# A change to a kernel

A Trainium2 kernel in raw Bass. Each change is traced through the code before it is run; then its result is given, and at the end why.

## The inputs

From the reference program:

~~~python
kernel_name = 'mk_dlrm_tower_d1_rec_r8_1dcc26'
~~~

The reference program's inputs, by name, type and shape:

~~~text
dense_ctx: float32 [512, 16]
ids: int32 [512, 32]
tbl_0: float32 [12500, 256]
tbl_1: float32 [1250, 256]
tbl_2: float32 [12500, 256]
tbl_3: float32 [1000, 256]
tbl_4: float32 [12500, 256]
tbl_5: float32 [1250, 256]
tbl_6: float32 [1250, 256]
tbl_7: float32 [1250, 256]
tbl_8: float32 [1250, 256]
tbl_9: float32 [12500, 256]
tbl_10: float32 [12500, 256]
tbl_11: float32 [1250, 256]
tbl_12: float32 [1000, 256]
tbl_13: float32 [1000, 256]
tbl_14: float32 [1250, 256]
tbl_15: float32 [1250, 256]
tbl_16: float32 [12500, 256]
tbl_17: float32 [12500, 256]
tbl_18: float32 [1250, 256]
tbl_19: float32 [1000, 256]
tbl_20: float32 [12500, 256]
tbl_21: float32 [1250, 256]
tbl_22: float32 [1250, 256]
tbl_23: float32 [1250, 256]
tbl_24: float32 [1000, 256]
tbl_25: float32 [1250, 256]
tbl_26: float32 [1250, 256]
tbl_27: float32 [1250, 256]
tbl_28: float32 [1000, 256]
tbl_29: float32 [1000, 256]
tbl_30: float32 [1000, 256]
tbl_31: float32 [1250, 256]
W_top1: float32 [512, 512]
b_top1: float32 [512]
W_top2: float32 [512, 256]
b_top2: float32 [256]
W_top3: float32 [256, 1]
~~~

## The kernel

This version passes the check below.

~~~python
from contextlib import ExitStack
import concourse.bass as bass
import numpy as np
from concourse import mybir
F32 = mybir.dt.float32
I32 = mybir.dt.int32
ALU = mybir.AluOpType
ACT = mybir.ActivationFunctionType
P = 128
B = 512
F = 32
D = 256
KD = D // P
CTX = 16
H1, H2 = 512, 256
KH1, KH2 = H1 // P, H2 // P
J = P // F
TILES = B // J
UNIT = 8
UNITS = TILES // UNIT
GRAM_PAIRS = TILES // 2
RING = 8
XT_RING = 8
S = F // 2
Q = 4
MM = S // Q
N = 128
WARM = 14
FIRST = 4
BATCHES = 4
BT = TILES // BATCHES
HOT = (1, 2)
LAST = BATCHES - 1
HOT_ROWS = (1000, 1000, 1000, 1250)
HF = len(HOT_ROWS)
HOT_FIELD = F - HF
CHUNKS = [-(-r // P) for r in HOT_ROWS]
CHUNK_AT = [sum(CHUNKS[:f]) for f in range(HF)]
MOST = max(CHUNKS)
def chunk_rows(f, c):
    return min(P, HOT_ROWS[f] - P * c)
A = 4
GATHERS = HOT_FIELD // A
PAIR = [p for b in range(BATCHES)
        for p in ([(b, v, i) for v in range(2) for i in range(GATHERS)] if b in HOT
                  else [(b, t) for t in range(BT // 2)])]
PAIRS = len(PAIR)
LAST_PAIR = PAIRS - 1
PLAIN = [p for p in range(PAIRS) if PAIR[p][0] not in HOT]
def gram_of(p):
    b, t = PAIR[p]
    return BT // 2 * b + t
def pairs_before(q):
    b, t = divmod(q, BT // 2)
    return PAIR.index((b, t // UNIT, GATHERS - 1) if b in HOT else (b, t)) + 1
GRAMS = []
for step in range(PAIRS):
    at = sum(map(len, GRAMS))
    due = [q for q in range(at, GRAM_PAIRS) if pairs_before(q) <= step]
    GRAMS.append(due[:2] if len(due) >= UNIT or (len(due) > 1 and PAIR[step][0] not in HOT) else due[:1])
STEP = {q: step for step in range(PAIRS) for q in GRAMS[step]}
ENDED = [[q // 4 for q in GRAMS[step] if q % 4 == 3] for step in range(PAIRS)]
TURN = []
for b in range(LAST):
    step = STEP[BT // 2 * b + BT // 2 - 1] + 2
    while max(map(len, GRAMS[step:step + 4])) > 1:
        step += 1
    TURN.append(step)
SHARE = 22
HOT_FROM = 6
def passes(step):
    layers = [{4: 16, 5: 4}.get(step - t, 10 if 0 <= step - t < 4 else 0) for t in TURN]
    return 4 + 8 * len(GRAMS[step]) + sum(layers)
HOT_LIST = [(HF * h + f, k, c) for h in range(len(HOT)) for f in range(HF) for k in range(KD) for c in range(CHUNKS[f])]
HOTS, at = [], 0
for step in range(PAIRS):
    many = max(0, (SHARE - passes(step)) // 2) if step >= HOT_FROM else 0
    HOTS.append(HOT_LIST[at:at + many])
    at += len(HOTS[-1])
HOT_BEGINS = {f: min(s for s in range(PAIRS) if any(x[0] == f for x in HOTS[s])) for f in range(HF * len(HOT))}
HOT_ENDS = {f: max(s for s in range(PAIRS) if any(x[0] == f for x in HOTS[s])) for f in range(HF * len(HOT))}
LAST_UNIT = UNITS - 1
CELLS = [(j, q) for j in range(J) for q in range(Q)]
DVE_CELLS, ACT_CELLS = CELLS[:9], CELLS[9:]
LAST_CELLS = [CELLS[:7], CELLS[7:13], CELLS[13:]]
LANE = np.arange(F)[:, None]
SLOT = np.arange(S)[None, :]
TAKES_UPPER = np.where(LANE < S, LANE >= SLOT, LANE - S < SLOT)
def samples(batch):
    return slice(batch * N, (batch + 1) * N)
def dlrm_tower(nc, table, ids, eye, takes_upper, ctx_t, w1z, w1c, b1, w2, b2, w3, y):
    with ExitStack() as stack:
        def sbuf(name, shape, dt=F32):
            return stack.enter_context(nc.sbuf_tensor(name, shape, dt))
        def psum(name, shape):
            return stack.enter_context(nc.psum_tensor(name, shape, F32))
        def sem(name):
            return stack.enter_context(nc.semaphore(name))
        ids_sb = sbuf("ids_sb", [P, B // J + 1], I32)
        row_number = sbuf("row_number", [P, B // J], I32)
        rows = sbuf("rows", [P, RING, D])
        identity = sbuf("identity", [P, P])
        b1_sb = sbuf("b1_sb", [P, KH1])
        b2_sb = sbuf("b2_sb", [P, KH2])
        w3_sb = sbuf("w3_sb", [P, KH2])
        upper_sb = sbuf("upper_sb", [P, UNIT, S], I32)
        row_number_t = sbuf("row_number_t", [P, len(HOT), F], I32)
        hot_number = sbuf("hot_number", [P, len(HOT), J, GATHERS], I32)
        ids_bc = sbuf("ids_bc", [P, J, HF, B // J + 1], I32)
        table_row = sbuf("table_row", [P, MOST], I32)
        hot_table = sbuf("hot_table", [P, sum(CHUNKS), D])
        one_hot = sbuf("one_hot", [P, 2, MOST, J, F])
        hot_xt = sbuf("hot_xt", [P, len(HOT), J, KD, F, F])
        xt = sbuf("xt", [P, XT_RING, 2, KD, P])
        slots = sbuf("slots", [P, 2, UNIT, F])
        z = sbuf("z", [P, MM, B])
        ctx_sb = sbuf("ctx_sb", [P, B])
        w1c_sb = sbuf("w1c_sb", [P, H1])
        w1z_sb = sbuf("w1z_sb", [P, MM, H1])
        w2_sb = sbuf("w2_sb", [P, KH1, H2])
        h1_sb = sbuf("h1_sb", [P, KH1, N])
        h2_sb = sbuf("h2_sb", [P, KH2, N])
        y_sb = sbuf("y_sb", [1, B])
        xt_ps = [psum(f"xt_ps{i}", [P, 2, KD, P]) for i in range(2)]
        gram_ps = [psum(f"gram_ps{i}", [P, UNIT, J, F]) for i in range(2)]
        mlp_ps = psum("mlp_ps", [P, 4, N])
        hot_ps = psum("hot_ps", [P, 2, J, KD, F])
        ids_loaded = sem("ids_loaded")
        identity_loaded = sem("identity_loaded")
        upper_loaded = sem("upper_loaded")
        ctx_loaded = sem("ctx_loaded")
        ctx_cleared = sem("ctx_cleared")
        w1_loaded = sem("w1_loaded")
        b1_loaded = sem("b1_loaded")
        b2_loaded = sem("b2_loaded")
        w3_loaded = sem("w3_loaded")
        w2_loaded = sem("w2_loaded")
        ids_bc_loaded = sem("ids_bc_loaded")
        hot_loaded = [sem(f"hot_table{f}_loaded") for f in range(HF)]
        table_rows = sem("table_rows")
        one_hot_ready = sem("one_hot_ready")
        hot_done = sem("hot_fields_done")
        hot_copied = sem("hot_field_pairs_copied")
        turned = sem("row_numbers_turned")
        hot_numbered = sem("hot_numbered")
        numbered = sem("numbered")
        rows_landed = [sem(f"rows_landed{i}") for i in range(RING)]
        transposed = sem("pairs_transposed")
        xt_ready = [sem("xt_even_ready"), sem("xt_odd_ready")]
        last_xt_ready = [sem("xt_126_ready"), sem("xt_127_ready")]
        gram_ready = sem("gram_pairs_ready")
        blocks_ready = sem("blocks_ready")
        last_blocks_ready = sem("last_blocks_ready")
        slots_ready = sem("slots_ready")
        z_dve = sem("z_dve")
        z_act = sem("z_act")
        z_pool = sem("z_pool")
        h1_done = sem("h1_done")
        h1_ready = sem("h1_ready")
        h2_done = sem("h2_done")
        h2_ready = sem("h2_ready")
        y_done = sem("y_done")
        y_ready = sem("y_ready")
        y_stored = sem("y_stored")
        def h1_ps(batch, n):
            if batch == LAST and n < 2:
                return xt_ps[n][:, 0, 0, :]
            if batch == LAST:
                return gram_ps[0][:, UNIT // 2 * (n - 2)].rearrange("p j f -> p (j f)")
            return mlp_ps[:, n % 2, :]
        def tile_ps(n):
            if n == 2 * PAIRS - 1:
                return hot_ps[:, 0].rearrange("p j k f -> p (j k f)").rearrange("p (k s) -> p k s", k=KD)
            return xt_ps[n // 2 % 2][:, n % 2]
        def product_ps(t):
            if t >= TILES - 2:
                return mlp_ps[:, t % 2, :]
            return gram_ps[t // UNIT % 2][:, t % UNIT].rearrange("p j f -> p (j f)")
        def h2_ps(batch, n):
            if batch == LAST and n == 1:
                return hot_ps[:, 0].rearrange("p j k f -> p (j k f)")[:, 0:N]
            return mlp_ps[:, 2 + n, :]
        def y_ps(batch):
            return mlp_ps[0:1, 0, :]
        def hot_place(pair):
            h, f = divmod(2 * pair, HF)
            return hot_xt[:, h, :, :, :, HOT_FIELD + f:HOT_FIELD + f + 2].rearrange("p j k s f -> p f (j k) s")
        block = stack.enter_context(nc.Block())
        @block.sync
        def _(sp):
            sp.dma_start(ids_sb[:], ids).then_inc(ids_loaded, 16)
            sp.dma_start(identity[:], eye).then_inc(identity_loaded, 16)
            def load_table(f):
                at = table.shape[0] - sum(HOT_ROWS[f:])
                full = HOT_ROWS[f] // P
                held = hot_table[:, CHUNK_AT[f]:CHUNK_AT[f + 1] if f + 1 < HF else sum(CHUNKS), :]
                sp.dma_start(held[:, 0:full, :], table[at:at + P * full, :].rearrange("(c p) d -> p c d", p=P)
                             ).then_inc(hot_loaded[f], 16)
                sp.dma_start(held[0:chunk_rows(f, full), full, :], table[at + P * full:at + HOT_ROWS[f], :]
                             ).then_inc(hot_loaded[f], 16)
            sp.wait_ge(transposed, 1)
            sp.dma_start(upper_sb[:], takes_upper).then_inc(upper_loaded, 16)
            sp.dma_start(ids_bc[:], ids.rearrange("(j f) t -> j f t", f=F)[None, :, HOT_FIELD:F, :]
                         .broadcast_to(ids_bc.shape)).then_inc(ids_bc_loaded, 16)
            load_table(0)
            sp.wait_ge(transposed, 3)
            load_table(1)
            sp.wait_ge(ctx_cleared, 1)
            sp.dma_start(ctx_sb[0:CTX, :], ctx_t).then_inc(ctx_loaded, 16)
            sp.dma_start(w1c_sb[0:CTX, :], w1c).then_inc(ctx_loaded, 16)
            sp.wait_ge(transposed, 6)
            load_table(2)
            sp.dma_start(w1z_sb[:], w1z).then_inc(w1_loaded, 16)
            sp.wait_ge(transposed, 9)
            load_table(3)
            sp.dma_start(b1_sb[:], b1).then_inc(b1_loaded, 16)
            sp.dma_start(w2_sb[:], w2.rearrange("(k p) n -> p k n", p=P)).then_inc(w2_loaded, 16)
            sp.dma_start(b2_sb[:], b2).then_inc(b2_loaded, 16)
            sp.dma_start(w3_sb[:], w3).then_inc(w3_loaded, 16)
            sp.wait_ge(y_ready, LAST + 1)
            sp.dma_start(y.rearrange("b o -> o b"), y_sb[:]).then_inc(y_stored, 16)
            sp.wait_ge(y_stored, 16)
        def spread(engine, copy, cells, done, u):
            engine.wait_ge(slots_ready, u + 1 if u < LAST_UNIT else u + 2)
            b, v = divmod(u, BT // UNIT)
            for j, q in cells:
                held = slots[F * j:F * j + F, u % 2, :, 0:S].rearrange("p g (m q) -> p m g q", q=Q)
                if b in HOT:
                    to = z[F * q:F * q + F, :, samples(b)].rearrange("p m (g j v) -> p m g j v", j=J, v=J)[:, :, :, j, v]
                else:
                    to = z[F * q:F * q + F].rearrange("p m (g j) -> p m g j", j=J)[:, :, UNIT * u:UNIT * (u + 1), j]
                last = copy(to, held[:, :, :, q])
            last.then_inc(done, 1)
        @block.gpsimd
        def _(pool):
            nc.gpsimd.iota(table_row[:], [[P, MOST]], base=0, channel_multiplier=1).then_inc(table_rows, 1)
            def gather(n, numbers):
                nc.gpsimd.indirect_dma_start(
                    rows[:, n % RING, :], None, table, bass.IndirectOffsetOnAxis(ap=numbers, axis=0),
                ).then_inc(rows_landed[n % RING], 16)
            for p in range(PAIRS):
                if p in (0, FIRST // 2):
                    pool.wait_ge(numbered, 1 if p == 0 else 2)
                if p >= RING // 2:
                    pool.wait_ge(transposed, p - RING // 2 + 1)
                b = PAIR[p][0]
                if b in HOT:
                    pool.wait_ge(hot_numbered, 1)
                for n in range(2):
                    if b in HOT:
                        v, i = PAIR[p][1:]
                        gather(2 * p + n, hot_number[:, HOT.index(b), 2 * v + n, i:i + 1])
                    else:
                        t = BT * b + 2 * PAIR[p][1] + n
                        gather(2 * p + n, row_number[:, t:t + 1])
            pool.wait_ge(transposed, PAIRS + 1)
            spread(pool, nc.gpsimd.tensor_copy, CELLS, z_pool, LAST_UNIT - 1)
            spread(pool, nc.gpsimd.tensor_copy, LAST_CELLS[2], z_pool, LAST_UNIT)
        def copy_pair(engine, copy, p):
            engine.wait_ge(transposed, p + 1)
            if PAIR[p][0] in HOT:
                b, v, i = PAIR[p]
                to = hot_xt[:, HOT.index(b), 2 * v:2 * v + 2, :, :, A * i:A * (i + 1)].rearrange("p j k s a -> p (j k) a s")
                held = xt_ps[p % 2][:].rearrange("p n k (a s) -> p (n k) a s", a=A)
                copy(to, held).then_inc(xt_ready[p % 2], 1)
                return
            place = PLAIN.index(p)
            if place >= XT_RING:
                engine.wait_ge(gram_ready, gram_of(PLAIN[place - XT_RING]) + 1)
            copy(xt[:, place % XT_RING], xt_ps[p % 2][:]).then_inc(xt_ready[p % 2], 1)
        LAST_PLACE = len(PLAIN) - 1
        def copy_last(engine, copy, i):
            engine.wait_ge(gram_ready, gram_of(PLAIN[LAST_PLACE - XT_RING]) + 1)
            engine.wait_ge(transposed, LAST_PAIR + 1 + i)
            copy(xt[:, LAST_PLACE % XT_RING, i], tile_ps(2 * LAST_PAIR + i)).then_inc(last_xt_ready[i], 1)
        def take_blocks(engine, copy, quadrants, u, tiles, pairs, done):
            engine.wait_ge(gram_ready, pairs)
            if u >= 2:
                engine.wait_ge(z_dve, u - 1)
                engine.wait_ge(z_act, u - 1)
            for j in quadrants:
                held = gram_ps[u % 2][F * j:F * j + F, tiles, j, :]
                if pairs == GRAM_PAIRS:
                    held = mlp_ps[F * j:F * j + F, 0:2, :].rearrange("p g (j f) -> p g j f", j=J)[:, :, j, :]
                last = copy(slots[F * j:F * j + F, u % 2, tiles, :], held)
            last.then_inc(done, 1)
        ALL, FIRST_SIX, LAST_TWO = slice(0, UNIT), slice(0, UNIT - 2), slice(UNIT - 2, UNIT)
        @block.vector
        def _(dve):
            def take_upper(u, tiles, taken, times):
                dve.wait_ge(upper_loaded, 16)
                dve.wait_ge(taken, times)
                nc.vector.copy_predicated(slots[:, u % 2, tiles, 0:S], upper_sb[:, tiles, :],
                                          slots[:, u % 2, tiles, S:F]).then_inc(slots_ready, 1)
            def relu2(batch, n):
                dve.wait_ge(b2_loaded, 16)
                dve.wait_ge(h2_done, batch * KH2 + (n + 1 if batch == LAST else KH2))
                nc.vector.tensor_scalar(h2_sb[:, n, 0:N], h2_ps(batch, n), b2_sb[:, n:n + 1], 0.0,
                                        ALU.add, ALU.max).then_inc(h2_ready, 1)
            def keep_y(batch):
                dve.wait_ge(y_done, batch + 1)
                nc.vector.tensor_copy(y_sb[0:1, samples(batch)], y_ps(batch)).then_inc(y_ready, 1)
            def unit(u):
                take_blocks(dve, nc.vector.tensor_copy, (0, 1), u, ALL, UNIT // 2 * (u + 1), blocks_ready)
                take_upper(u, ALL, blocks_ready, 2 * (u + 1))
                if u < LAST_UNIT - 1:
                    spread(dve, nc.vector.tensor_copy, DVE_CELLS, z_dve, u)
            dve.wait_ge(ids_loaded, 16)
            for tiles in (slice(0, FIRST), slice(FIRST, TILES)):
                some = ids_sb[:, tiles]
                nc.vector.tensor_tensor(row_number[:, tiles], some, ids_sb[:, TILES:TILES + 1].broadcast_to(some.shape),
                                        ALU.add).then_inc(numbered, 1)
            nc.vector.memset(ctx_sb[:], 0.0)
            nc.vector.memset(w1c_sb[:], 0.0).then_inc(ctx_cleared, 1)
            dve.wait_ge(numbered, 2)
            for h, b in enumerate(HOT):
                done = nc.vector.transpose(row_number_t[:, h, :], row_number[:, BT * b:BT * (b + 1)])
            done.then_inc(turned, 1)
            dve.wait_ge(turned, 1)
            for a in range(A):
                for j in range(J):
                    done = nc.vector.tensor_copy(hot_number[F * a:F * a + F, :, j, :],
                                                 row_number_t[F * j:F * j + F, :, a:HOT_FIELD:A])
            done.then_inc(hot_numbered, 1)
            def mark(field):
                h, f = divmod(field, HF)
                c = CHUNKS[f]
                if field == 0:
                    dve.wait_ge(ids_bc_loaded, 16)
                    dve.wait_ge(table_rows, 1)
                if field >= 2:
                    dve.wait_ge(hot_done, field - 1)
                to = one_hot[:, field % 2, 0:c]
                number = ids_bc[:, :, f, BT * HOT[h]:BT * (HOT[h] + 1)]
                nc.vector.tensor_tensor(to, number[:, None].broadcast_to(to.shape),
                                        table_row[:, 0:c, None, None].broadcast_to(to.shape),
                                        ALU.is_equal).then_inc(one_hot_ready, 1)
            for p in range(LAST_PAIR):
                if p % 2 == 0:
                    copy_pair(dve, nc.vector.tensor_copy, p)
                for u in ENDED[p]:
                    unit(u)
                for field in HOT_BEGINS:
                    if p == (HOT_ENDS[field - 2] + 1 if field >= 2 else HOT_FROM - 2):
                        mark(field)
                for batch in range(LAST):
                    if p == TURN[batch] + KH1:
                        for n in range(KH2):
                            relu2(batch, n)
                    if p == TURN[batch] + KH1 + 1:
                        keep_y(batch)
            copy_last(dve, nc.vector.tensor_copy, 1)
            take_blocks(dve, nc.vector.tensor_copy, (0, 1), LAST_UNIT, FIRST_SIX, GRAM_PAIRS - 1, blocks_ready)
            take_upper(LAST_UNIT, FIRST_SIX, blocks_ready, 2 * UNITS)
            take_blocks(dve, nc.vector.tensor_copy, (0, 1), LAST_UNIT, LAST_TWO, GRAM_PAIRS, last_blocks_ready)
            take_upper(LAST_UNIT, LAST_TWO, last_blocks_ready, 2)
            spread(dve, nc.vector.tensor_copy, LAST_CELLS[0], z_dve, LAST_UNIT)
            for n in range(KH2):
                relu2(LAST, n)
            keep_y(LAST)
        @block.scalar
        def _(act):
            def relu1(batch, n):
                act.wait_ge(b1_loaded, 16)
                act.wait_ge(h1_done, batch * KH1 + (n + 1))
                nc.scalar.activation(h1_sb[:, n, 0:N], h1_ps(batch, n), ACT.Relu,
                                     bias=b1_sb[:, n:n + 1]).then_inc(h1_ready, 1)
            def copy_hot(pair):
                act.wait_ge(hot_done, 2 * (pair + 1))
                nc.scalar.copy(hot_place(pair), hot_ps[:].rearrange("p f j k s -> p f (j k) s")).then_inc(hot_copied, 1)
            for p in range(LAST_PAIR):
                for pair in range(HF * len(HOT) // 2):
                    if p == HOT_ENDS[2 * pair + 1] + 1:
                        copy_hot(pair)
                for u in ENDED[p]:
                    take_blocks(act, nc.scalar.copy, (2, 3), u, ALL, UNIT // 2 * (u + 1), blocks_ready)
                if p % 2 == 1:
                    copy_pair(act, nc.scalar.copy, p)
                for u in ENDED[p - 1] if p else []:
                    if u < LAST_UNIT - 1:
                        spread(act, nc.scalar.copy, ACT_CELLS, z_act, u)
                for batch in range(LAST):
                    if TURN[batch] <= p < TURN[batch] + KH1:
                        relu1(batch, p - TURN[batch])
            copy_last(act, nc.scalar.copy, 0)
            take_blocks(act, nc.scalar.copy, (2, 3), LAST_UNIT, FIRST_SIX, GRAM_PAIRS - 1, blocks_ready)
            take_blocks(act, nc.scalar.copy, (2, 3), LAST_UNIT, LAST_TWO, GRAM_PAIRS, last_blocks_ready)
            spread(act, nc.scalar.copy, LAST_CELLS[1], z_act, LAST_UNIT)
            for n in range(KH1):
                relu1(LAST, n)
        @block.tensor
        def _(pe):
            def transpose(n):
                pe.wait_ge(rows_landed[n % RING], 16 * (n // RING + 1))
                for k in range(KD):
                    done = nc.tensor.transpose(tile_ps(n)[:, k, :], rows[:, n % RING, k * P:(k + 1) * P], identity[:])
                return done
            def transposes(p):
                if p >= 2:
                    pe.wait_ge(xt_ready[p % 2], p // 2)
                transpose(2 * p)
                transpose(2 * p + 1).then_inc(transposed, 1)
            def last_transposes():
                pe.wait_ge(xt_ready[1], LAST_PAIR // 2)
                transpose(2 * LAST_PAIR).then_inc(transposed, 1)
                pe.wait_ge(hot_copied, HF * len(HOT) // 2)
                transpose(2 * LAST_PAIR + 1).then_inc(transposed, 1)
            def product(t):
                b, rest = divmod(t, BT)
                for k in range(KD):
                    if b in HOT:
                        v, g = divmod(rest, UNIT)
                        x = hot_xt[:, HOT.index(b), v, k, J * g:J * (g + 1), :].rearrange("p s f -> p (s f)")
                    else:
                        x = xt[:, PLAIN.index(PAIR.index((b, rest // 2))) % XT_RING, t % 2, k, :]
                    done = nc.tensor.matmul(product_ps(t), x, x, start=(k == 0), stop=(k == KD - 1))
                return done
            def hot(field, k, c):
                h, f = divmod(field, HF)
                if k == 0 and c == 0:
                    if h == 0:
                        pe.wait_ge(hot_loaded[f], 32)
                    pe.wait_ge(one_hot_ready, field + 1)
                    if field >= 2 and field % 2 == 0:
                        pe.wait_ge(hot_copied, field // 2)
                r = chunk_rows(f, c)
                done = nc.tensor.matmul(hot_ps[:, field % 2, :, k, :], hot_table[0:r, CHUNK_AT[f] + c, k * P:(k + 1) * P],
                                        one_hot[0:r, field % 2, c], start=(c == 0), stop=(c == CHUNKS[f] - 1))
                if k == KD - 1 and c == CHUNKS[f] - 1:
                    done.then_inc(hot_done, 1)
            def gram(q):
                u = q // 4
                last = pairs_before(q) - 1
                if q // (BT // 2) in HOT:
                    if q % UNIT == 0:
                        pe.wait_ge(xt_ready[0], last // 2 + 1)
                        pe.wait_ge(xt_ready[1], (last + 1) // 2)
                        pe.wait_ge(hot_copied, HF // 2 * (HOT.index(q // (BT // 2)) + 1))
                else:
                    pe.wait_ge(xt_ready[last % 2], last // 2 + 1)
                if q % 4 == 0 and u >= 2:
                    pe.wait_ge(blocks_ready, 2 * (u - 1))
                product(2 * q)
                product(2 * q + 1).then_inc(gram_ready, 1)
            def last_gram():
                pe.wait_ge(y_ready, LAST)
                pe.wait_ge(last_xt_ready[0], 1)
                product(TILES - 2)
                pe.wait_ge(last_xt_ready[1], 1)
                product(TILES - 1).then_inc(gram_ready, 1)
            def context(batch, n):
                pe.wait_ge(ctx_loaded, 32)
                if batch and n == 0:
                    pe.wait_ge(y_ready, batch)
                nc.tensor.matmul(h1_ps(batch, n), w1c_sb[:, n * P:(n + 1) * P], ctx_sb[:, samples(batch)],
                                 start=True, stop=False)
            def z_complete(batch):
                pe.wait_ge(w1_loaded, 16)
                units = BT // UNIT * (batch + 1) - (batch == LAST)
                pe.wait_ge(z_dve, units)
                pe.wait_ge(z_act, units)
                if batch == LAST:
                    pe.wait_ge(z_pool, 2)
            def layer1(batch, n):
                for m in range(MM):
                    done = nc.tensor.matmul(h1_ps(batch, n), w1z_sb[:, m, n * P:(n + 1) * P], z[:, m, samples(batch)],
                                            start=False, stop=(m == MM - 1))
                done.then_inc(h1_done, 1)
            def layer2(batch, n, chunks):
                pe.wait_ge(w2_loaded, 16)
                for k in chunks:
                    pe.wait_ge(h1_ready, batch * KH1 + (k + 1))
                    last = nc.tensor.matmul(h2_ps(batch, n), w2_sb[:, k, n * P:(n + 1) * P],
                                            h1_sb[:, k, 0:N], start=(k == 0), stop=(k == KH1 - 1))
                    if k == KH1 - 1:
                        last.then_inc(h2_done, 1)
            def layer3(batch):
                pe.wait_ge(w3_loaded, 16)
                for k in range(KH2):
                    pe.wait_ge(h2_ready, batch * KH2 + (k + 1 if batch == LAST else KH2))
                    last = nc.tensor.matmul(y_ps(batch), w3_sb[:, k:k + 1], h2_sb[:, k, 0:N], start=(k == 0),
                                            stop=(k == KH2 - 1))
                last.then_inc(y_done, 1)
            pe.wait_ge(identity_loaded, 16)
            for p in range(LAST_PAIR):
                transposes(p)
                if p == LAST_PAIR - 1:
                    last_transposes()
                for q in GRAMS[p]:
                    gram(q)
                for batch in range(LAST):
                    n = p - TURN[batch]
                    if 0 <= n < KH1:
                        if n == 0:
                            z_complete(batch)
                        if n:
                            pe.wait_ge(h1_ready, batch * KH1 + n)
                        context(batch, n)
                        layer1(batch, n)
                    if n == KH1:
                        pe.wait_ge(h1_ready, batch * KH1 + KH1)
                        for i in range(KH2):
                            layer2(batch, i, range(KH1))
                    if n == KH1 + 1:
                        layer3(batch)
                for field, k, c in HOTS[p]:
                    hot(field, k, c)
            gram(GRAM_PAIRS - 2)
            last_gram()
            pe.wait_ge(last_xt_ready[0], 1)
            pe.wait_ge(last_xt_ready[1], 1)
            pe.wait_ge(blocks_ready, 2 * LAST_UNIT)
            for n in range(KH1):
                context(LAST, n)
            for _ in range(WARM):
                nc.tensor.transpose(hot_ps[:, 1].rearrange("p j k f -> p (j k f)")[:, 0:N], identity[:], identity[:])
            z_complete(LAST)
            layer1(LAST, 0)
            for k in range(KH1):
                if k + 1 < KH1:
                    layer1(LAST, k + 1)
                for n in range(KH2):
                    layer2(LAST, n, [k])
            layer3(LAST)
def kernel(**inputs):
    import concourse.bacc as bacc
    from concourse.bass_utils import run_bass_kernel_spmd
    tables = [np.asarray(inputs[f"tbl_{f}"]) for f in range(F)]
    first_row = np.concatenate([[0], np.cumsum([t.shape[0] for t in tables])[:-1]]).astype(np.int32)
    w1 = np.asarray(inputs["W_top1"])
    pair_row = np.zeros((F, F), np.int64)
    pair_row[np.triu_indices(F, k=1)] = np.arange(F * (F - 1) // 2)
    w1z = np.zeros((P, MM, H1), w1.dtype)
    for lane in range(F):
        for slot in range(S):
            other = slot + S * int(TAKES_UPPER[lane, slot])
            if lane != other and not (lane >= S and other == lane - S):
                w1z[F * (slot % Q) + lane, slot // Q] = w1[pair_row[min(lane, other), max(lane, other)]]
    arrays = {
        "table": np.concatenate(tables),
        "ids": np.concatenate([np.asarray(inputs["ids"]).reshape(B // J, P).T, np.tile(first_row, J)[:, None]], axis=1),
        "eye": np.eye(P, dtype=np.float32),
        "takes_upper": np.repeat(np.tile(TAKES_UPPER.astype(np.int32), (J, 1))[:, None, :], UNIT, axis=1),
        "ctx_t": np.ascontiguousarray(np.asarray(inputs["dense_ctx"]).T),
        "w1z": w1z,
        "w1c": np.ascontiguousarray(w1[F * (F - 1) // 2:]),
        "b1": np.ascontiguousarray(np.asarray(inputs["b_top1"]).reshape(KH1, P).T),
        "w2": np.asarray(inputs["W_top2"]),
        "b2": np.ascontiguousarray(np.asarray(inputs["b_top2"]).reshape(KH2, P).T),
        "w3": np.ascontiguousarray(np.asarray(inputs["W_top3"]).reshape(KH2, P).T),
    }
    nc = bacc.Bacc("TRN2", target_bir_lowering=False, num_devices=1)
    drams = [nc.dram_tensor(f"in_{name}", a.shape, mybir.dt.from_np(a.dtype), kind="ExternalInput").ap()
             for name, a in arrays.items()]
    y = nc.dram_tensor("out_y", (B, 1), F32, kind="ExternalOutput").ap()
    dlrm_tower(nc, *drams, y)
    result = run_bass_kernel_spmd(nc, [{f"in_{name}": a for name, a in arrays.items()}], core_ids=[0])
    return result.results[0]["out_y"]
~~~

## The check

Each version is built for the chip and then run in the instruction-level simulator with its race detector on. The run must end, and the outputs must be finite and agree with the reference within bounds. A version can fail by a data race, a semaphore race, a deadlock, NaN or inf, wrong values, a read of memory that it has not written, or a refusal by the build. The simulator fills memory that was never written with NaN and refuses most reads of bytes that still belong to an earlier tile.

## Change 1, to the kernel above

~~~diff
--- before.py
+++ after.py
@@ -53,29 +53,30 @@
 def pairs_before(q):
     b, t = divmod(q, BT // 2)
     return PAIR.index((b, t // UNIT, GATHERS - 1) if b in HOT else (b, t)) + 1
-GRAMS = []
+APART = 2
+RELU1, LAYER2, RELU2, LAYER3, KEEP = 4, 5, 6, 7, 8
+GRAMS, TURN = [], []
+def layer_passes(step):
+    return sum({LAYER2: 16, LAYER3: 4}.get(step - t, 10 if 0 <= step - t < 4 else 0) for t in TURN)
 for step in range(PAIRS):
     at = sum(map(len, GRAMS))
-    due = [q for q in range(at, GRAM_PAIRS) if pairs_before(q) <= step]
-    GRAMS.append(due[:2] if len(due) >= UNIT or (len(due) > 1 and PAIR[step][0] not in HOT) else due[:1])
-STEP = {q: step for step in range(PAIRS) for q in GRAMS[step]}
+    due = [q for q in range(at, GRAM_PAIRS) if pairs_before(q) + (step < PAIRS - 8) <= step]
+    most = 2 if layer_passes(step) < 10 else 1 if layer_passes(step) < 16 else 0
+    GRAMS.append(due[:most if len(due) >= UNIT or PAIR[step][0] not in HOT else min(most, 1)])
+    TURN += [step + APART for q in GRAMS[step] if q % (BT // 2) == BT // 2 - 1]
 ENDED = [[q // 4 for q in GRAMS[step] if q % 4 == 3] for step in range(PAIRS)]
-TURN = []
-for b in range(LAST):
-    step = STEP[BT // 2 * b + BT // 2 - 1] + 2
-    while max(map(len, GRAMS[step:step + 4])) > 1:
-        step += 1
-    TURN.append(step)
-SHARE = 22
+SHARE = 24
 HOT_FROM = 6
 def passes(step):
-    layers = [{4: 16, 5: 4}.get(step - t, 10 if 0 <= step - t < 4 else 0) for t in TURN]
-    return 4 + 8 * len(GRAMS[step]) + sum(layers)
+    return 4 + 8 * len(GRAMS[step]) + layer_passes(step)
 HOT_LIST = [(HF * h + f, k, c) for h in range(len(HOT)) for f in range(HF) for k in range(KD) for c in range(CHUNKS[f])]
 HOTS, at = [], 0
 for step in range(PAIRS):
     many = max(0, (SHARE - passes(step)) // 2) if step >= HOT_FROM else 0
-    HOTS.append(HOT_LIST[at:at + many])
+    if at and HOTS[-1] and HOT_LIST[at:] and HOT_LIST[at - 1][0] != HOT_LIST[at][0] and HOT_LIST[at][0] % 2 == 0:
+        many = 0
+    now = HOT_LIST[at:at + many]
+    HOTS.append([x for x in now if x[0] // 2 == now[0][0] // 2])
     at += len(HOTS[-1])
 HOT_BEGINS = {f: min(s for s in range(PAIRS) if any(x[0] == f for x in HOTS[s])) for f in range(HF * len(HOT))}
 HOT_ENDS = {f: max(s for s in range(PAIRS) if any(x[0] == f for x in HOTS[s])) for f in range(HF * len(HOT))}
@@ -163,18 +164,18 @@
         y_ready = sem("y_ready")
         y_stored = sem("y_stored")
         def h1_ps(batch, n):
-            if batch == LAST and n < 2:
-                return xt_ps[n][:, 0, 0, :]
-            if batch == LAST:
+            if batch == LAST and n == 1:
+                return xt_ps[1][:, 0, 0, :]
+            if batch == LAST and n > 1:
                 return gram_ps[0][:, UNIT // 2 * (n - 2)].rearrange("p j f -> p (j f)")
-            return mlp_ps[:, n % 2, :]
+            return mlp_ps[:, n, :]
         def tile_ps(n):
             if n == 2 * PAIRS - 1:
                 return hot_ps[:, 0].rearrange("p j k f -> p (j k f)").rearrange("p (k s) -> p k s", k=KD)
             return xt_ps[n // 2 % 2][:, n % 2]
         def product_ps(t):
             if t >= TILES - 2:
-                return mlp_ps[:, t % 2, :]
+                return xt_ps[0][:, 1, t % 2, :]
             return gram_ps[t // UNIT % 2][:, t % UNIT].rearrange("p j f -> p (j f)")
         def h2_ps(batch, n):
             if batch == LAST and n == 1:
@@ -281,7 +282,7 @@
             for j in quadrants:
                 held = gram_ps[u % 2][F * j:F * j + F, tiles, j, :]
                 if pairs == GRAM_PAIRS:
-                    held = mlp_ps[F * j:F * j + F, 0:2, :].rearrange("p g (j f) -> p g j f", j=J)[:, :, j, :]
+                    held = xt_ps[0][F * j:F * j + F, 1].rearrange("p g (j f) -> p g j f", j=J)[:, :, j, :]
                 last = copy(slots[F * j:F * j + F, u % 2, tiles, :], held)
             last.then_inc(done, 1)
         ALL, FIRST_SIX, LAST_TWO = slice(0, UNIT), slice(0, UNIT - 2), slice(UNIT - 2, UNIT)
@@ -344,12 +345,15 @@
                     if p == (HOT_ENDS[field - 2] + 1 if field >= 2 else HOT_FROM - 2):
                         mark(field)
                 for batch in range(LAST):
-                    if p == TURN[batch] + KH1:
+                    if p == TURN[batch] + RELU2:
                         for n in range(KH2):
                             relu2(batch, n)
-                    if p == TURN[batch] + KH1 + 1:
+                    if p == TURN[batch] + KEEP:
                         keep_y(batch)
             copy_last(dve, nc.vector.tensor_copy, 1)
+            for batch in range(LAST):
+                if TURN[batch] + KEEP >= LAST_PAIR:
+                    keep_y(batch)
             take_blocks(dve, nc.vector.tensor_copy, (0, 1), LAST_UNIT, FIRST_SIX, GRAM_PAIRS - 1, blocks_ready)
             take_upper(LAST_UNIT, FIRST_SIX, blocks_ready, 2 * UNITS)
             take_blocks(dve, nc.vector.tensor_copy, (0, 1), LAST_UNIT, LAST_TWO, GRAM_PAIRS, last_blocks_ready)
@@ -362,7 +366,7 @@
         def _(act):
             def relu1(batch, n):
                 act.wait_ge(b1_loaded, 16)
-                act.wait_ge(h1_done, batch * KH1 + (n + 1))
+                act.wait_ge(h1_done, batch * KH1 + (n + 1 if batch == LAST else KH1))
                 nc.scalar.activation(h1_sb[:, n, 0:N], h1_ps(batch, n), ACT.Relu,
                                      bias=b1_sb[:, n:n + 1]).then_inc(h1_ready, 1)
             def copy_hot(pair):
@@ -380,8 +384,9 @@
                     if u < LAST_UNIT - 1:
                         spread(act, nc.scalar.copy, ACT_CELLS, z_act, u)
                 for batch in range(LAST):
-                    if TURN[batch] <= p < TURN[batch] + KH1:
-                        relu1(batch, p - TURN[batch])
+                    if p == TURN[batch] + RELU1:
+                        for n in range(KH1):
+                            relu1(batch, n)
             copy_last(act, nc.scalar.copy, 0)
             take_blocks(act, nc.scalar.copy, (2, 3), LAST_UNIT, FIRST_SIX, GRAM_PAIRS - 1, blocks_ready)
             take_blocks(act, nc.scalar.copy, (2, 3), LAST_UNIT, LAST_TWO, GRAM_PAIRS, last_blocks_ready)
@@ -443,7 +448,6 @@
                 product(2 * q)
                 product(2 * q + 1).then_inc(gram_ready, 1)
             def last_gram():
-                pe.wait_ge(y_ready, LAST)
                 pe.wait_ge(last_xt_ready[0], 1)
                 product(TILES - 2)
                 pe.wait_ge(last_xt_ready[1], 1)
@@ -493,19 +497,18 @@
                     if 0 <= n < KH1:
                         if n == 0:
                             z_complete(batch)
-                        if n:
-                            pe.wait_ge(h1_ready, batch * KH1 + n)
                         context(batch, n)
                         layer1(batch, n)
-                    if n == KH1:
+                    if n == LAYER2:
                         pe.wait_ge(h1_ready, batch * KH1 + KH1)
                         for i in range(KH2):
                             layer2(batch, i, range(KH1))
-                    if n == KH1 + 1:
+                    if n == LAYER3:
                         layer3(batch)
                 for field, k, c in HOTS[p]:
                     hot(field, k, c)
-            gram(GRAM_PAIRS - 2)
+            for q in range(sum(map(len, GRAMS[:LAST_PAIR])), GRAM_PAIRS - 1):
+                gram(q)
             last_gram()
             pe.wait_ge(last_xt_ready[0], 1)
             pe.wait_ge(last_xt_ready[1], 1)
~~~

### Trace

1. Hunks in order.
 - Schedule: `GRAMS` and `TURN` are built together; `pairs_before(q) + (step < PAIRS - 8)` delays grams; `layer_passes` throttles them; `STEP` goes.
 - `SHARE` 24; `HOTS` is cut at field pairs with an empty step between.
 - `h1_ps`: `mlp_ps[:, n, :]` for early batches and for n = 0 of the last. `product_ps(126/127)` moves to `xt_ps[0][:, 1, t % 2, :]`; `take_blocks` reads there.
 - DVE: `relu2` at TURN+6, `keep_y` at TURN+8, with a tail loop.
 - ACT: all four `relu1` at TURN+4, waiting for `h1_done` of the whole batch.
 - PE: `last_gram` loses `y_ready`; the `h1_ready` wait between layer-1 groups goes; layers 2 and 3 move to TURN+5 and +7; leftover grams run after the loop.

2. Constants: PAIRS = 60 (16+14+14+16), LAST_PAIR = 59, GRAM_PAIRS = 64. `pairs_before`: q+1 in batch 0; 23 and 30 in batch 1; 37 and 44 in batch 2; 45..60 in batch 3.
 Steps 2..17 take q = 0..15, so TURN[0] = 19. Step 24 is layer 2: none. 25: [16,17]; 26..30: 18..22; 31: [23,24]; 32..37: 25..30; 38: [31,32], so TURN[1] = 40. 39..43: 33..37; 44: [38,39]; 45: none; 46..49: 40..47 by twos, so TURN[2] = 51. 50: [48,49]; 51..54: 50..53; 55: [54,55]; 56: none; 57: [56,57]; 58: [58,59]; 59: [60,61].

3. Is a gram lost or doubled? PE loops to step 58, so `sum(map(len, GRAMS[:LAST_PAIR]))` = 60 and the tail runs 60, 61, 62, then `last_gram` does 63. `ENDED[59]` is empty (neither 60 nor 61 is 3 mod 4), and unit 14 ends at step 58, inside every loop. Each gram appears once.

4. HOTS: pairs of fields hold 32, 36, 32, 36 items. Field pair (0,1) takes steps 6..11, gap 12; (2,3) 13..18, gap 19; (4,5) 20..26, gap 27; (6,7) 28..34. All 136 are placed. Does `now[0][0]` fail on an empty `now`? The comprehension body never runs then.
 Marks fall at DVE p = 4, 4, 9, 12, 16, 19, 24, 27; the fields begin on PE at 6, 8, 13, 15, 20, 23, 28, 30. `copy_hot` falls at ACT p = 12, 19, 27, 35; PE's `hot_copied` waits are at 13, 20, 28. Batch 1's first gram (step 25) needs 2 copies, made at p = 19; batch 2's (step 38) needs 4, the last at p = 35. Every wait looks back in the step order.

5. Can the delayed grams choke the xt ring? `copy_pair` at p = 52 (place 24) needs gram 48, run at step 50; p = 53: 49 at 50; 54: 50 at 51; 55: 51 at 52; 56: 52 at 53; 57: 53 at 54; 58: 54 at 55. `copy_last` needs `gram_ready` 56, met at step 55. No cycle.

6. Bank reuse by grams: q = 40 at 46 wants `blocks_ready` 18 (unit 8, step 41); q = 44 at 48 wants 20 (unit 9, step 44); q = 48 at 50 wants 22 (unit 10, step 47); q = 56 at 57 wants 26 (unit 12, step 52); q = 60 wants 28 (unit 13, step 55). Each is also behind a later DVE copy through `transposes`, so a surplus ACT increment cannot stand in there.

7. Layer 1 in `mlp_ps`: four columns of 128 fp32, one 2 KiB bank. Does a start clear an earlier group? On PSUM accumulation the Trainium skill says a first matmul clears written bits, not data, and each group finishes within its own step. ACT reads only after `h1_done` reaches `batch * KH1 + KH1`, and PE's next mlp write, layer 2, waits for `h1_ready` `batch * KH1 + KH1`. So neither the removed wait nor the overlap of h2 with columns 2 and 3 leaves a collision. `relu2` waits for both h2 groups; layer 3 waits for both `h2_ready`; the next context waits `y_ready`.

8. Timing of layers: batch 2 has relu1 at 55, layer 2 at 56, relu2 at 57, layer 3 at 58, keep at 59. Step 59 is outside DVE's loop; `TURN[batch] + KEEP >= LAST_PAIR` gives 59 >= 59 and keeps exactly batch 2 (the others: 27, 48). `copy_last` ahead of it needs `transposed` 61, which PE issues in step 58 without needing y. `z_complete` at 19, 40, 51 follows ACT's spreads at 18, 39, 50. No deadlock.

9. The moved products. xt_ps[0] last held pair 58. Does PE know that DVE has read it? `gram(62)` has last = 58 and waits `xt_ready[0]` for 30, exactly the increment of `copy_pair(58)`; it precedes `last_gram`. Tile 118 sits in xt_ps[1] and tile 119 in hot_ps, so the copies beside the products use other banks. `xt_ps[0][F*j:F*j+F, 1]` is [32, 2, 128], giving [32, 2, 32] per quadrant, as `slots` wants. Both readers wait for `gram_ready` 64; DVE has quadrants 0, 1 and ACT 2, 3.

10. Last batch: h1 groups open in mlp, xt_ps[1] and the two banks of gram_ps[0]; none writes xt_ps[0], which is still being read. `context(LAST, 0)` still waits `y_ready` 3, so the wait removed from `last_gram` is not missed: the products left mlp. h2 column 2 starts in mlp after h1 group 0 is complete and read (`h1_ready` 13), and y column 0 after `relu2(LAST, 0)`. h2's second group is in hot_ps, past the warm transposes. All ordered.

11. Semaphore counts: DVE's `take_upper(14)` waits `blocks_ready` 30. Could ACT's unit-15 first-six increment replace DVE's own unit-14 one? Unit 14 on DVE now comes after `copy_pair(58)`, so gram 62 does not follow it, and ACT's first six wait for `z_dve` 14, `z_act` 14 and gram_ready 63. Formally, ACT 16 and DVE 14 make 30. DVE's own copies stand ahead of that wait in its queue, gated by gram 59, three grams before gram 62. For trouble, ACT must overtake those copies by that whole stretch. The before-version holds the same shape (units 10 and 11 at steps 45 and 47, with no later DVE copy between), so it is not a new class, but this is a residual risk rather than a closed point.
 PE's own wait for 30 also has `last_xt_ready[1]`, an increment behind DVE's unit 14.

12. Weighing: schedule, ring, banks and waits agree on every count traced. The riskiest new access is product 126 into `xt_ps[0][:, 1, 0, :]`, closed by `pe.wait_ge(xt_ready[last % 2], last // 2 + 1)` in `gram(62)`. The weakest spot is the substitution in step 11, which would appear as a semaphore race. The forecast is a pass.

Verdict before the run: it passes the check (chance of passing: 83 in 100).

### Result

The version failed with a semaphore race.

~~~text
SemaphoreRace: Activation (I-1285) increments semaphore 136:blocks_ready from 30 to 31 and is not ordered after DVE (I-942)'s wait for it >= 30, which can be met by DVE (I-939) (incremented it to 30) and also by this update: on hardware the wait may pass after either.
~~~

## Trying a fix

Step 11 found it: I-1285 is ACT's unit-15 first-six increment, 30 to 31; I-942 is DVE's `take_upper(14)` wait for 30, and I-939 DVE's own increment. ACT must wait for `slots_ready` 15, as its `spread` does for earlier units; unit 14's goes to Pool.

~~~diff
--- before.py
+++ after.py
@@ -389,4 +389,5 @@
                             relu1(batch, n)
             copy_last(act, nc.scalar.copy, 0)
+            act.wait_ge(slots_ready, LAST_UNIT)
             take_blocks(act, nc.scalar.copy, (2, 3), LAST_UNIT, FIRST_SIX, GRAM_PAIRS - 1, blocks_ready)
             take_blocks(act, nc.scalar.copy, (2, 3), LAST_UNIT, LAST_TWO, GRAM_PAIRS, last_blocks_ready)
~~~

`slots_ready` reaches 15 only after DVE's wait for 30, so ACT's next increment follows both that wait and all 30 increments, which also covers PE's later wait. Only DVE raises `slots_ready`. No cycle appears: unit 14 needs gram 59 and ACT's step-58 copy, both earlier, and `copy_last` stays ahead of the new wait. The remaining risk is a fault elsewhere in the moved banks that this race hid. Chance of passing: 90 in 100.

The patched version passed the check.

The run confirms the diagnosis and one added wait; the patched version was not run on a chip. The wait cures the fault by ordering ACT's first-six copies behind `take_upper(14)`. It gives up any overlap of those copies with DVE's unit-14 work. `pe.wait_ge(blocks_ready, 2 * LAST_UNIT)` ahead of `gram(62)` would order them behind all 30 increments, but would hold PE instead.

## Why change 1 failed

The race message shows the rule: an increment that a wait did not count, but that could meet it in place of one that it counted, must follow the wait or all the increments that it counted. Before the change gram 59 ran at step 56, so `unit(14)` preceded `copy_pair(58)`, on which `gram(62)` waits. The change moves gram 59 to step 58, where `unit(14)` follows `copy_pair(58)`, so nothing orders ACT's first-six increment behind DVE's unit-14 increment or behind the wait for 30. On hardware DVE could read `slots` before its copy lands, a same-engine hazard on the Trainium skill's VectorE page, if ACT came very early; harm is unclear.

The trace in hindsight. Step 11 reached the exact pair and the right sum, "ACT 16 and DVE 14 make 30", then set it aside on two grounds. The first was a distance in time, "three grams before gram 62", which is no order. The second, that "The before-version holds the same shape (units 10 and 11 at steps 45 and 47", is false. At p = 46 ACT runs `spread` for `ENDED[45]`, which is unit 10 and waits for `slots_ready` 11, the increment that `take_upper(10)` makes. ACT's unit-11 blocks come only at p = 47, behind that wait.

The guard `if u < LAST_UNIT - 1` in the ACT loop shows that unit 14 lacks this link, and step 11 itself saw that no DVE copy behind unit 14 ordered gram 62. With both missing, the finding should have decided the forecast. Step 12 ranked it as the weakest spot and still forecast a pass.

To carry over. When a schedule change moves a unit later, list for each shared-semaphore wait which wait on the other engine orders that engine's next increment behind it or behind all the increments that it counts. Check the units exempted by a guard separately, and do not accept a gap in time as an order.
